# Query parts stored once in DRAM and replicated on load, key parts stored in two orders, with the normalisation moved to the Scalar engine and the output bias added in one pass

A Trainium2 kernel in raw Bass, reviewed for correctness before it was run.

## The reference

~~~python
import numpy as np
import jax
import jax.numpy as jnp
def _softmax(x, axis=-1):
    return jax.nn.softmax(x, axis=axis)
def _gelu(x):
    return jax.nn.gelu(x, approximate=True)
def _silu(x):
    return jax.nn.silu(x)
def _sigmoid(x):
    return jax.nn.sigmoid(x)
def _layernorm(x, axis=-1, eps=1e-05):
    m = jnp.mean(x, axis=axis, keepdims=True)
    v = jnp.var(x, axis=axis, keepdims=True)
    return (x - m) / jnp.sqrt(v + eps)
def _scatter_add(tgt, idx, src, axis=0):
    return tgt.at[idx].add(src)
def _segment_sum(src, seg, n):
    return jax.ops.segment_sum(src, seg, n)
kernel_name = 'mk_prb_d1_jaxref_r8_ab6775'
def setup_inputs(seed: int=0):
    np.random.seed(seed)
    _w = jnp.asarray
    def _L0_attn_setup():
        import jax, jax.numpy as jnp
        import numpy as np
        NUM_HEADS = 16
        PAD_ID = 0.0
        key = jax.random.key(seed)
        ks = jax.random.split(key, 9)
        B, T, C = (2, 256, 128)
        x = jax.random.normal(ks[0], (B, T, C), dtype=jnp.float32)
        lim = (6.0 / (C + C)) ** 0.5
        def w(k):
            return jax.random.uniform(k, (C, C), dtype=jnp.float32, minval=-lim, maxval=lim)
        def b(k):
            return jax.random.uniform(k, (C,), dtype=jnp.float32)
        return {'x': x, 'wq_w': w(ks[1]), 'wq_b': b(ks[2]), 'wk_w': w(ks[3]), 'wk_b': b(ks[4]), 'wv_w': w(ks[5]), 'wv_b': b(ks[6]), 'wo_w': w(ks[7]), 'wo_b': b(ks[8])}
    _L0_attn_in = _L0_attn_setup()
    def _L0_ffn_setup():
        import jax, jax.numpy as jnp
        import numpy as np
        N_EXP = 8
        TOP_K = 2
        CAPACITY_FACTOR = 1.25
        key = jax.random.key(seed)
        ks = jax.random.split(key, 5)
        B, T, D = (4, 128, 128)
        H = 4 * D
        E = N_EXP
        x = jax.random.normal(ks[0], (B, T, D), jnp.float32)
        gate_w = jax.random.normal(ks[1], (D, E), jnp.float32) * 0.02
        c_fc = jax.random.normal(ks[2], (E, D, H), jnp.float32) * 0.02
        fc_bias = jnp.zeros((E, 1, H), jnp.float32)
        c_proj = jax.random.normal(ks[3], (E, H, D), jnp.float32) * 0.02
        proj_bias = jnp.zeros((E, 1, D), jnp.float32)
        return dict(x=x, gate_w=gate_w, c_fc=c_fc, fc_bias=fc_bias, c_proj=c_proj, proj_bias=proj_bias)
    _L0_ffn_in = _L0_ffn_setup()
    _d = {'L0_attn_x': _L0_attn_in['x'], 'L0_attn_wq_w': _L0_attn_in['wq_w'], 'L0_attn_wq_b': _L0_attn_in['wq_b'], 'L0_attn_wk_w': _L0_attn_in['wk_w'], 'L0_attn_wk_b': _L0_attn_in['wk_b'], 'L0_attn_wv_w': _L0_attn_in['wv_w'], 'L0_attn_wv_b': _L0_attn_in['wv_b'], 'L0_attn_wo_w': _L0_attn_in['wo_w'], 'L0_attn_wo_b': _L0_attn_in['wo_b'], 'L0_ffn_gate_w': _L0_ffn_in['gate_w'], 'L0_ffn_c_fc': _L0_ffn_in['c_fc'], 'L0_ffn_fc_bias': _L0_ffn_in['fc_bias'], 'L0_ffn_c_proj': _L0_ffn_in['c_proj'], 'L0_ffn_proj_bias': _L0_ffn_in['proj_bias']}
    _x0 = _d['L0_attn_x']
    _d['L0_attn_x'] = jax.random.normal(jax.random.fold_in(jax.random.key(seed), 1), (8, 512, 128), dtype=_x0.dtype)
    del _x0
    return _d
def reference(L0_attn_x, L0_attn_wq_w, L0_attn_wq_b, L0_attn_wk_w, L0_attn_wk_b, L0_attn_wv_w, L0_attn_wv_b, L0_attn_wo_w, L0_attn_wo_b, L0_ffn_gate_w, L0_ffn_c_fc, L0_ffn_fc_bias, L0_ffn_c_proj, L0_ffn_proj_bias):
    def _L0_attn_ref(x, wq_w, wq_b, wk_w, wk_b, wv_w, wv_b, wo_w, wo_b):
        import jax, jax.numpy as jnp
        import numpy as np
        NUM_HEADS = 16
        PAD_ID = 0.0
        B, T, C = x.shape
        H = NUM_HEADS
        Dh = C // H
        scale = Dh ** (-0.5)
        q = (x @ wq_w.T + wq_b).reshape(B, T, H, Dh)
        k = (x @ wk_w.T + wk_b).reshape(B, T, H, Dh)
        v = (x @ wv_w.T + wv_b).reshape(B, T, H, Dh)
        scores = jnp.einsum('bthd,bshd->bhts', q, k) * scale
        key_mask = (x[:, :, 0] != PAD_ID)[:, None, None, :]
        scores = jnp.where(key_mask, scores, -jnp.inf)
        attn = jax.nn.softmax(scores, axis=-1)
        out = jnp.einsum('bhts,bshd->bthd', attn, v).reshape(B, T, C)
        return out @ wo_w.T + wo_b
    def _L0_ffn_ref(x, gate_w, c_fc, fc_bias, c_proj, proj_bias):
        import jax, jax.numpy as jnp
        import numpy as np
        N_EXP = 8
        TOP_K = 2
        CAPACITY_FACTOR = 1.25
        B, T, D = x.shape
        n = B * T
        E, k = (N_EXP, TOP_K)
        cap = int(CAPACITY_FACTOR * n * k / E)
        xt = x.reshape(n, D)
        logits = xt @ gate_w
        top_logits, top_idx = jax.lax.top_k(logits, k)
        masked = jnp.full_like(logits, -jnp.inf)
        masked = masked.at[jnp.arange(n)[:, None], top_idx].set(top_logits)
        router_probs = jax.nn.softmax(masked, axis=-1)
        exp_mask = jax.nn.one_hot(top_idx, E, dtype=jnp.int32)
        exp_mask = jnp.transpose(exp_mask, (1, 0, 2))
        exp_rank = jnp.cumsum(exp_mask.reshape(k * n, E), axis=0) - 1
        exp_rank = exp_rank.reshape(k, n, E)
        exp_mask = exp_mask * (exp_rank < cap).astype(jnp.int32)
        used_capacity = jnp.sum(exp_mask, axis=(0, 1))
        exp_rank = jnp.sum(exp_mask * exp_rank, axis=-1)
        exp_weights = exp_mask.astype(x.dtype) * router_probs[None]
        rank_oh = jax.nn.one_hot(exp_rank, cap, dtype=x.dtype)
        cb_weight = jnp.einsum('kne,knc->nec', exp_weights, rank_oh)
        sec_mask = (cb_weight != 0).astype(x.dtype)
        exp_batches = jnp.einsum('nec,nd->ecd', sec_mask, xt)
        h = jnp.einsum('ecd,edh->ech', exp_batches, c_fc) + fc_bias
        h = jax.nn.gelu(h, approximate=False)
        exp_out = jnp.einsum('ech,ehd->ecd', h, c_proj) + proj_bias
        out = jnp.einsum('nec,ecd->nd', cb_weight, exp_out)
        return out.reshape(B, T, D)
    x = L0_attn_x
    xn = _layernorm(x, axis=-1)
    x = x + _L0_attn_ref(xn, L0_attn_wq_w, L0_attn_wq_b, L0_attn_wk_w, L0_attn_wk_b, L0_attn_wv_w, L0_attn_wv_b, L0_attn_wo_w, L0_attn_wo_b) + _L0_ffn_ref(xn, L0_ffn_gate_w, L0_ffn_c_fc, L0_ffn_fc_bias, L0_ffn_c_proj, L0_ffn_proj_bias)
    return x
_drawn_inputs = setup_inputs
def setup_inputs(seed=0):
    import zlib
    import numpy as np
    out = dict(_drawn_inputs(seed))
    spreads = {'L0_ffn_fc_bias': (0.0, 0.625), 'L0_ffn_proj_bias': (0.0, 0.1)}
    factors = {'L0_attn_wk_b': 8.0}
    for name, (base, spread) in spreads.items():
        noise = np.random.default_rng([zlib.crc32(name.encode()), seed]).standard_normal(out[name].shape)
        drawn = base * np.exp(spread * noise) if base else spread * noise
        out[name] = jnp.asarray(drawn.astype(out[name].dtype))
    for name, factor in factors.items():
        out[name] = (out[name] * factor).astype(out[name].dtype)
    return out
~~~

## The kernel before

This version passed the check below.

Parts that the change does not touch are left out, as marked.

~~~python
from contextlib import ExitStack
import concourse.bass as bass
from concourse import mybir
from concourse.alu_op_type import AluOpType as ALU
F32 = mybir.dt.float32
F32R = mybir.dt.float32r
I32 = mybir.dt.int32
ACT = mybir.ActivationFunctionType
AX = mybir.AxisListType
P = 128
B, T, C = 8, 512, 128
H, DH = 16, 8
E, TOPK = 8, 2
HID = 4 * C
N = B * T
CAP = int(1.25 * N * TOPK / E)
SLOTS = E * CAP
NT = N // P
TT = T // P
HC = HID // P
ST = CAP // P
SCALE = float(DH) ** -0.5
EPS = 1e-5
MASKED = -float(2 ** 100)
UH = 8
UNITS = H // UH
GROUPS = 2 * TT
GB = UNITS * GROUPS
HALVES = 2 * UNITS
ROWS = 4 * DH
TAIL = 2 * ROWS
MASKROW = TAIL + 4
BIGSLOT = 4.0 * SLOTS
CH = [(0, 512), (512, 512), (1024, 256)]
NCH = len(CH)
KN = TOPK * NT
EXPERTS_FROM, EXPERTS_TO = 2, 6
assert 2 * (EXPERTS_TO - EXPERTS_FROM) == E
N_CONST = 13
WR_DMAS, LOAD_DMAS = 4, 5
ZERO_DMAS, ROW_DMAS = 5, 6
D_FIRST = (GROUPS + 4) * TT
D_TURN = GB * TT + 4
D_EXPERTS = 2 * 2 * NCH
D_EXPERTS_FROM = D_FIRST + EXPERTS_FROM * D_TURN + D_TURN
class Count:
    def __init__(self, base=0):
        self.base, self.local, self.turn, self.per, self.since = base, 0, None, 0, 0
    def enter(self, turn, per):
        self.base, self.local = self.base + self.local, 0
        self.turn, self.per = turn, per
        self.since = 0
    def leave(self, turns):
        assert self.local == self.per, (self.local, self.per)
        self.base, self.local, self.turn = self.base + turns * self.per, 0, None
    def step(self, k=1):
        self.local += k
# ... lines 58 to 60 left out
    def value(self, k=0):
        if self.turn is None:
            return self.least(k)
        return self.turn * self.per + self.least(k)
def build(nc, x, wq, wk, wv, gate, wo, bq, bk, bv, bo, c_fc, fcb, c_proj, pjb, ident_d, prefix_d, keys_d, tail_d, out):
    with ExitStack() as ctx:
        def sb(name, shape, dt=F32):
            return ctx.enter_context(nc.sbuf_tensor(name, shape, dt))
        def ps(name):
            return ctx.enter_context(nc.psum_tensor(name, [P, 512], F32))
        def sem(name):
            return ctx.enter_context(nc.semaphore(name))
        q_stack = nc.dram_tensor("q_stack", [B, H * ROWS, T], F32, kind="Internal").ap()
        k_stack = nc.dram_tensor("k_stack", [B, H * ROWS, T], F32, kind="Internal").ap()
        mask_row = nc.dram_tensor("mask_row", [B, T], F32, kind="Internal").ap()
        slot_x = nc.dram_tensor("slot_x", [SLOTS, C], F32, kind="Internal").ap()
        slot_y = nc.dram_tensor("slot_y", [SLOTS, C], F32, kind="Internal").ap()
        ident = sb("ident", [P, P])
        prefix = sb("prefix", [P, P])
        ones = sb("ones", [P, P])
        keys = sb("keys", [P, 2 * E])
        wq_s, wk_s, wo_s = sb("wq_s", [C, C]), sb("wk_s", [C, C]), sb("wo_s", [C, C])
        wvg_s = sb("wvg_s", [C, C + E])
        bq_s, bk_s = sb("bq_s", [C, 1]), sb("bk_s", [C, 1])
        bv_s, bo_s = sb("bv_s", [P, C]), sb("bo_s", [P, C])
        acc = sb("acc", [P, NT, C])
        xn_all = sb("xn_all", [P, NT, C])
        v_all = sb("v_all", [P, NT, C])
        K = [sb(f"K{u}", [P, UH, T], F32R) for u in range(UNITS)]
        Q = [sb(f"Q{u}", [P, UH // 2, T], F32R) for u in range(UNITS)]
# ... lines 91 to 108 left out
        fcb_s = [sb(f"fcb{q}", [P, HC]) for q in range(2)]
        pjb_s = [sb(f"pjb{q}", [P, C]) for q in range(2)]
        hid_f = hid[:, :, :].rearrange("p a b -> p (a b)")
        parts = {(w, q): hid_f[:, (2 * w + q) * 2 * T:(2 * w + q + 1) * 2 * T].rearrange("p (s t) -> p s t", s=2)
                 for w in range(2) for q in range(2)}
        xst = [xe[:, TT * q:TT * (q + 1), :] for q in range(2)]
        xT = [xeT[:, T * q:T * (q + 1)] for q in range(2)]
        stats = [sb(f"stats{q}", [P, TT, 6]) for q in range(2)]
        mv = [sb(f"mv{q}", [P, TT, 2]) for q in range(2)]
        var = [sb(f"var{q}", [P, TT]) for q in range(2)]
        std = [sb(f"std{q}", [P, TT]) for q in range(2)]
        rstd = [sb(f"rstd{q}", [P, TT]) for q in range(2)]
        mrow = [sb(f"mrow{q}", [1, T], F32R) for q in range(2)]
        logit = sb("logit", [P, NT, E])
        r_eq = sb("r_eq", [P, NT, E])
        r_key = sb("r_key", [P, NT, E])
        top = sb("top", [P, TOPK, NT])
        kmax = sb("kmax", [P, NT])
        hot = sb("hot", [P, KN, E])
        scan = sb("scan", [P, KN, E])
        rank = sb("rank", [P, KN, E])
        keep = sb("keep", [P, KN])
        gap = sb("gap", [P, NT])
        prob = sb("prob", [P, KN])
        wgt = sb("wgt", [P, KN])
# ... lines 134 to 137 left out
        bA = [ps(f"bA{n}") for n in range(4)]
        bD = [ps(f"bD{n}") for n in range(3)]
        bPV = ps("bPV")
        s_const = sem("s_const")
        s_fill = sem("s_fill")
        s_rows = sem("s_rows")
        s_xin = [sem("s_xin0"), sem("s_xin1")]
        s_var = sem("s_var")
        s_std = sem("s_std")
        s_xn = sem("s_xn")
        s_tp = sem("s_tp")
        s_copy = sem("s_copy")
        s_xT = sem("s_xT")
        s_qk = sem("s_qk")
        s_hi = sem("s_hi")
        s_lo = sem("s_lo")
        s_vg = sem("s_vg")
        s_ve = sem("s_ve")
        s_mask = sem("s_mask")
        s_wr = [sem("s_wr0"), sem("s_wr1")]
        s_hot = sem("s_hot")
        s_rank = sem("s_rank")
        s_gap = sem("s_gap")
        s_gexp = sem("s_gexp")
        s_ranks = sem("s_ranks")
# ... lines 163 to 166 left out
        s_chain = sem("s_chain")
        s_load = [[sem(f"s_load{u}{q}") for q in range(2)] for u in range(UNITS)]
        s_st = sem("s_st")
        s_exp = sem("s_exp")
# ... lines 171 to 191 left out
        slot_y_v = slot_y.rearrange("(e s p) c -> e p s c", s=ST, p=P)
        def rows(t, b, k=0, n=TT):
            return t[:, bass.ds(b * TT + k, n), :]
        def wait(eng, s, value):
            if not isinstance(value, int) or value > 0:
                eng.wait_ge(s, value)
# ... lines 198 to 220 left out
        def _(sp):
            def load_x(b, q):
                sp.dma_start(rows(acc, b), rows(x_v, b)).then_inc(s_xin[q], 16)
            load_x(0, 0)
            load_x(1, 1)
            for t, src in ((ident, ident_d), (wq_s, wq), (bq_s, bq), (wk_s, wk), (bk_s, bk)):
                sp.dma_start(t[:], src).then_inc(s_const, 16)
            sp.dma_start(wvg_s[:, 0:C], wv).then_inc(s_const, 16)
            sp.dma_start(wvg_s[:, C:C + E], gate).then_inc(s_const, 16)
            sp.dma_start(bv_s[:], bv.to_broadcast([P, C])).then_inc(s_const, 16)
            sp.dma_start(bo_s[:], bo.to_broadcast([P, C])).then_inc(s_const, 16)
            for t, src in ((tail, tail_d), (prefix, prefix_d), (keys, keys_d), (wo_s, wo)):
                sp.dma_start(t[:], src).then_inc(s_const, 16)
            def write_stacks(b, q):
                sp.wait_ge(s_lo, b * 2 + 2)
                pq = parts[0, q].rearrange("p s t -> p (s t)")
                pk = parts[1, q]
                dq = q_stack[b].rearrange("(c r s) t -> c r (s t)", r=2, s=2)
                dk = k_stack[b].rearrange("(c s) t -> c s t", s=4)
                sp.dma_start(dq, pq[:, None, :].to_broadcast([P, 2, 2 * T])).then_inc(s_wr[q], 16)
                for s in range(2):
                    sp.dma_start(dk[:, 2 * s:2 * s + 2, :], pk[:, s:s + 1, :].to_broadcast([P, 2, T])).then_inc(s_wr[q], 16)
                sp.wait_ge(s_mask, b + 1)
                sp.dma_start(mask_row[bass.ds(b, 1), :], mrow[q][:].bitcast(F32)).then_inc(s_wr[q], 16)
            def step(b, q):
                sp.wait_ge(s_xn, b + 1)
                load_x(b + 2, q)
                if not isinstance(b, int) or b > 0:
                    write_stacks(b - 1, 1 - q)
            step(0, 0)
            with sp.Fori(0, B // 2 - 2) as i:
                for q in range(2):
                    step(i * 2 + q + 1, 1 - q)
            step(B - 3, 1)
            write_stacks(B - 3, 1)
            def load_quad(b, u, q):
                pair0 = u * (UH // 2) + 2 * q
                qs = q_stack[b].rearrange("(pair r) t -> r pair t", r=2 * ROWS)
                ks = k_stack[b].rearrange("(pair e r) t -> e r pair t", e=2, r=ROWS)
                kd = K[u][:, 4 * q:4 * q + 4, :].bitcast(F32).rearrange("p (pair e) t -> p e pair t", e=2)
                sp.dma_start(Q[u][0:2 * ROWS, 2 * q:2 * q + 2, :].bitcast(F32), qs[:, pair0:pair0 + 2, :]).then_inc(s_load[u][q], 16)
                for e in range(2):
                    sp.dma_start(kd[e * ROWS:(e + 1) * ROWS, e, :, :], ks[e, :, pair0:pair0 + 2, :]
                                 ).then_inc(s_load[u][q], 16)
                sp.dma_start(K[u][MASKROW:MASKROW + 1, 4 * q:4 * q + 4, :].bitcast(F32),
                             mask_row[bass.ds(b, 1), None, :].to_broadcast([1, 4, T])).then_inc(s_load[u][q], 16)
                sp.dma_start(Q[u][TAIL:TAIL + 4, 2 * q:2 * q + 2, :].bitcast(F32), zeros4[:].bitcast(F32)).then_inc(s_load[u][q], 16)
            def max_rows(u, q, m):
                sp.wait_ge(s_ne, m + 1)
                for pair in range(2):
                    sp.dma_start(Q[u][TAIL:TAIL + 4, 2 * q + pair, :].bitcast(F32),
                                 nmT[q][4 * pair:4 * pair + 4, :].bitcast(F32)).then_inc(s_nq[q], 16)
            sp.wait_ge(s_rows, ROW_DMAS * 16)
            for q in range(2):
                sp.wait_ge(s_wr[q], (B // 2 - 1) * WR_DMAS * 16)
            for q in range(2):
                load_quad(0, 0, q)
            write_stacks(B - 2, 0)
            for q in range(2):
                load_quad(0, 1, q)
            write_stacks(B - 1, 1)
            for q in range(2):
                sp.wait_ge(s_wr[q], B // 2 * WR_DMAS * 16)
            for q in range(2):
                max_rows(0, q, q)
            def load_rows(e):
                sp.dma_start(xe[:], slot_x_v[e]).then_inc(s_xe, 16)
            def load_experts(b):
                e = b * 2 - 2 * EXPERTS_FROM
                sp.wait_ge(s_put, KN * 16)
                load_rows(e)
                for q in range(2):
                    sp.dma_start(wfc[q][:], c_fc[e + q]).then_inc(s_w[q], 16)
                    sp.dma_start(wpj[q][:], c_pj_v[e + q]).then_inc(s_w[q], 16)
                    sp.dma_start(fcb_s[q][:], fcb[e + q]).then_inc(s_w[q], 16)
                    sp.dma_start(pjb_s[q][:], pjb[e + q].to_broadcast([P, C])).then_inc(s_w[q], 16)
            def experts(b):
                for q in range(2):
# ... lines 299 to 306 left out
            def turn(b, with_experts, last):
# ... lines 308 to 310 left out
                m = b * HALVES + 2
                max_rows(1, 0, m)
                if last:
                    max_rows(1, 1, m + 1)
                    return
                sp.wait_ge(s_st, through + 4 * 4)
                load_quad(b + 1, 0, 0)
                sp.wait_ge(s_st, through + 4 * 8)
                load_quad(b + 1, 0, 1)
                max_rows(1, 1, m + 1)
                sp.wait_ge(s_st, through + 4 * 12)
                load_quad(b + 1, 1, 0)
                max_rows(0, 0, m + 2)
                sp.wait_ge(s_st, through + 4 * 16)
                load_quad(b + 1, 1, 1)
                max_rows(0, 1, m + 3)
                if with_experts:
                    experts(b)
            each_turn(sp, [], turn)
            for b in range(B):
                sp.wait_ge(s_comb, b + 1)
                sp.dma_start(rows(out_v, b), rows(acc, b)).then_inc(s_out, 16)
            sp.wait_ge(s_out, B * 16)
        @block.gpsimd
        def _(pool):
            for t in (K[0], K[1], Q[0], Q[1], zeros4):
                nc.gpsimd.memset(t[:].bitcast(F32), 0.0).then_inc(s_fill, 1)
            pool.wait_ge(s_fill, 5)
            pool.wait_ge(s_const, N_CONST * 16)
            for u in range(UNITS):
                kt = K[u][TAIL:TAIL + 4, :, :].bitcast(F32).rearrange("p (pair e) t -> p e pair t", e=2)
                for e in range(2):
                    pool.dma_start(kt[:, e], tail[0:4, e:e + 1, :].to_broadcast([4, UH // 2, T])).then_inc(s_rows, 16)
                pool.dma_start(Q[u][MASKROW:MASKROW + 1, :, :].bitcast(F32),
                               tail[4:5, 0:1, :].to_broadcast([1, UH // 2, T])).then_inc(s_rows, 16)
            def front(b, q):
                pool.wait_ge(s_xn, b + 1)
                pool.wait_ge(s_xT, b + 1)
                wait(pool, s_wr[q], (b - q) * (WR_DMAS * 16 // 2))
                nc.gpsimd.tensor_tensor(rows(acc, b), rows(acc, b), bo_s[:, None, :].to_broadcast([P, TT, C]), ALU.add)
                nc.gpsimd.tensor_scalar(mrow[q][:], xT[q][0:1, :], 0.0, MASKED, ALU.is_equal, ALU.mult).then_inc(s_mask, 1)
                if not isinstance(b, int) or b > 0:
                    add_bv(b - 1)
            def add_bv(b):
                pool.wait_ge(s_ve, b * 2 + 2)
                nc.gpsimd.tensor_tensor(rows(v_all, b), rows(v_all, b), bv_s[:, None, :].to_broadcast([P, TT, C]), ALU.add)
            each_batch(pool, front)
            add_bv(B - 1)
            per = SLOTS * C // P // ZERO_DMAS
            zeros = v_aug[:].rearrange("p j h c -> p (j h c)")
            assert per == TT * H * 32
            nc.gpsimd.memset(v_aug[:], 0.0).then_inc(s_fill, 1)
            pool.wait_ge(s_fill, 6)
            for h in range(ZERO_DMAS):
                pool.dma_start(slot_x.rearrange("(p h r) c -> h p (r c)", p=P, h=ZERO_DMAS)[h], zeros).then_inc(s_zero, 16)
            pool.wait_ge(s_zero, ZERO_DMAS * 16)
            for q in range(2):
                va = v_aug[:].rearrange("p j (u r) c -> p (j u) r c", u=UNITS)
                nc.gpsimd.memset(va[:, :, 4 * q:4 * q + 4, 16 + q], 1.0).then_inc(s_fill, 1)
            steps = [0]
            def link(ins):
                ins.then_inc(s_slots, 1)
                steps[0] += 1
                pool.wait_ge(s_slots, steps[0])
            pool.wait_ge(s_ranks, 1)
            pool.wait_ge(s_scan, 1)
            flat = [t[:].rearrange("p n e -> p (n e)") for t in (scan, total, rank, hot)]
            link(nc.gpsimd.tensor_tensor(flat[0], flat[0], flat[1], ALU.subtract))
            link(nc.gpsimd.tensor_tensor(flat[2], flat[0], flat[2], ALU.add))
            nc.gpsimd.tensor_tensor(scan[:], hot[:], keys[:, None, E:2 * E].to_broadcast([P, KN, E]), ALU.mult)
            link(nc.gpsimd.tensor_tensor(flat[2], flat[2], flat[3], ALU.mult))
            for half in (4, 2, 1):
                nc.gpsimd.tensor_tensor(rank[:, :, 0:half], rank[:, :, 0:half], rank[:, :, half:2 * half], ALU.add)
                link(nc.gpsimd.tensor_tensor(scan[:, :, 0:half], scan[:, :, 0:half], scan[:, :, half:2 * half], ALU.add))
            r_at, r_base = rank[:, :, 0], scan[:, :, 0]
            link(nc.gpsimd.tensor_scalar(keep[:], r_at, float(CAP), None, ALU.is_lt))
            link(nc.gpsimd.tensor_tensor(slot_f[:], r_at, keep[:], ALU.mult))
            link(nc.gpsimd.tensor_tensor(slot_f[:], slot_f[:], r_base, ALU.add))
            nc.gpsimd.tensor_copy(get_i[:], slot_f[:])
            link(nc.gpsimd.tensor_scalar(put_f[:], keep[:], -BIGSLOT, BIGSLOT, ALU.mult, ALU.add))
            link(nc.gpsimd.tensor_tensor(put_f[:], put_f[:], slot_f[:], ALU.add))
            pool.wait_ge(s_prob, 1)
            nc.gpsimd.tensor_tensor(wgt[:], prob[:], keep[:], ALU.mult)
            link(nc.gpsimd.tensor_copy(put_i[:], put_f[:]))
            pool.wait_ge(s_zero, ZERO_DMAS * 16)
            pool.wait_ge(s_copy, B)
            for k in range(TOPK):
                for n in range(NT):
                    col = k * NT + n
                    pool.indirect_dma_start(slot_x, bass.IndirectOffsetOnAxis(ap=put_i[:, col:col + 1], axis=0),
                                            xn_all[:, n, :], None, bounds_check=SLOTS - 1, oob_is_err=False
                                            ).then_inc(s_put, 16)
            pool.wait_ge(s_slot, E * 16 + 16)
            for b in range(B):
                for k in range(TOPK):
                    for n in range(TT):
                        col = k * NT + b * TT + n
                        pool.indirect_dma_start(gathered(b, k * TT + n), None, slot_y,
                                                bass.IndirectOffsetOnAxis(ap=get_i[:, col:col + 1], axis=0),
                                                bounds_check=SLOTS - 1, oob_is_err=False).then_inc(s_get[b], 16)
            for b in range(B):
                pool.wait_ge(s_get[b], TOPK * TT * 16)
        @block.scalar
        def _(act):
            def high(b, q):
                wait(act, s_wr[q], (b - q) * (WR_DMAS * 16 // 2))
                for w, bias in ((0, bq_s), (1, bk_s)):
                    act.wait_ge(s_qk, b * 2 + w + 1)
                    nc.scalar.activation(parts[w, q][:, 0, :].bitcast(F32R), bA[2 + w][:], ACT.Identity, bias=bias[:]
                                         ).then_inc(s_hi, 1)
            def values(b):
                for h in range(2):
                    act.wait_ge(s_vg, b * 2 + h + 1)
                    pv = bD[h][:, 0:2 * (C + E)].rearrange("p (n c) -> p n c", n=2)
                    nc.scalar.copy(rows(v_all, b, 2 * h, 2), pv[:, :, 0:C])
                    nc.scalar.copy(rows(logit, b, 2 * h, 2), pv[:, :, C:C + E]).then_inc(s_ve, 1)
            def front(b, q):
                act.wait_ge(s_var, b + 1)
                nc.scalar.activation(std[q][:], var[q][:], ACT.Sqrt).then_inc(s_std, 1)
                if not isinstance(b, int) or b > 0:
                    high(b - 1, 1 - q)
                    values(b - 1)
                act.wait_ge(s_tp, b + 1)
                wait(act, s_vg, (b - 1) * 2)
                wait(act, s_mask, b - 1)
                nc.scalar.copy(xT[q], bA[q][:]).then_inc(s_xT, 1)
                nc.scalar.copy(rows(xn_all, b), xst[q]).then_inc(s_copy, 1)
            each_batch(act, front)
            high(B - 1, 1)
            values(B - 1)
            act.wait_ge(s_gap, 1)
            nc.scalar.activation(gap[:], gap[:], ACT.Exp).then_inc(s_gexp, 1)
            act.wait_ge(s_rank, 1)
            nc.scalar.copy(rank[:].rearrange("p n e -> p (n e)"), bD[2][:])
            nc.scalar.copy(total[:].rearrange("p n e -> p (n e)"), bPV[:]).then_inc(s_ranks, 1)
            def maxima(m, q, k):
                act.wait_ge(s_nt, m + 1)
                wait(act, s_nq[q], k * 32)
                nc.scalar.copy(nmT[q][:], bA[0][0:8, :]).then_inc(s_ne, 1)
            def group(b, g, last=False, first=False):
# ... lines 451 to 459 left out
                for h in range(4):
                    act.wait_ge(s_st, n * 4 + h + 1)
                    if h == 0:
                        wait(act, s_pv, n - 1)
                    nc.scalar.activation(probs[:, (g % 2) * 4 + h, :], bA[h][:], ACT.Exp, scale=SCALE).then_inc(s_exp, 1)
            def fill_v(b):
                wait(act, s_pv, b * GB)
                if isinstance(b, int) and b == 0:
                    act.wait_ge(s_fill, 8)
                va = v_aug[:].rearrange("p j (u r) c -> p (j u) r c", u=UNITS)
                vs = rows(v_all, b).rearrange("p j (u r c) -> p (j u) r c", u=UNITS, c=DH)
                for q in range(2):
                    last = nc.scalar.copy(va[:, :, 4 * q:4 * q + 4, DH * q:DH * (q + 1)], vs[:, :, 4 * q:4 * q + 4, :])
                last.then_inc(s_vaug, 1)
            def sums(unit):
                act.wait_ge(s_pv, (unit + 1) * GROUPS)
                nc.scalar.copy(pv_s[:], bPV[:]).then_inc(s_pvo, 1)
            def experts(b):
                for q in range(2):
                    e = b * 2 - 2 * EXPERTS_FROM + q
                    for hc in range(HC):
                        for c, (c0, w) in enumerate(CH):
                            k = hc * NCH + c
                            act.wait_ge(s_up, e * (HC * NCH) + k + 1)
                            nc.scalar.activation(hid[:, hc, c0:c0 + w], bA[k % 4][:, 0:w], ACT.Gelu,
                                                 bias=fcb_s[q][:, hc:hc + 1]).then_inc(s_ge, 1)
            maxima(0, 0, 0)
            for g in range(4):
                group(0, g, first=True)
            def turn(b, with_experts, last):
# ... lines 490 to 496 left out
                if with_experts:
                    experts(b)
            each_turn(act, [], turn)
        @block.vector
        def _(dve):
            chain = [0]
            def link(ins):
                ins.then_inc(s_chain, 1)
                chain[0] += 1
                dve.wait_ge(s_chain, chain[0])
            F = 3
            def norm(b, q):
                dve.wait_ge(s_xin[q], (b - q) * 8 + 16)
                for k in range(TT):
                    last = nc.vector.bn_stats(stats[q][:, k, :], rows(acc, b, k, 1).rearrange("p n c -> p (n c)"))
                last.then_inc(s_chain, 1)
                dve.wait_ge(s_chain, b * F + 1)
                nc.vector.memset(var[q][:], 0.0)
                for k in range(TT):
                    last = nc.vector.bn_aggr(mv[q][:, k, :], stats[q][:, k, :])
                last.then_inc(s_chain, 1)
                dve.wait_ge(s_chain, b * F + 2)
                nc.vector.tensor_scalar(var[q][:], mv[q][:, :, 1], EPS, None, ALU.add).then_inc(s_var, 1)
                dve.wait_ge(s_std, b + 1)
                nc.vector.reciprocal(rstd[q][:], std[q][:]).then_inc(s_chain, 1)
                dve.wait_ge(s_chain, b * F + 3)
                wait(dve, s_tp, b - 1)
                wait(dve, s_copy, b - 1)
                for k in range(TT):
                    last = nc.vector.tensor_scalar(xst[q][:, k, :], rows(acc, b, k, 1).rearrange("p n c -> p (n c)"),
                                                   mv[q][:, k, 0:1], rstd[q][:, k:k + 1], ALU.subtract, ALU.mult)
                last.then_inc(s_xn, 1)
            def late(b, q):
                for w, bias in ((0, bq_s), (1, bk_s)):
                    dve.wait_ge(s_hi, b * 2 + w + 1)
                    nc.vector.scalar_tensor_tensor(out=parts[w, q][:, 1, :].bitcast(F32R), in0=bA[2 + w][:], scalar=bias[:],
                                                   in1=parts[w, q][:, 0, :], op0=ALU.add, op1=ALU.subtract).then_inc(s_lo, 1)
            def front(b, q):
                norm(b, q)
                if not isinstance(b, int) or b > 0:
                    late(b - 1, 1 - q)
            nc.vector.memset(ones[:], 1.0).then_inc(s_slot, 16)
            each_batch(dve, front)
            late(B - 1, 1)
            chain[0] = B * F
            dve.wait_ge(s_const, N_CONST * 16)
            lg = logit[:]
            hot_k = hot[:].rearrange("p (k n) e -> p k n e", k=TOPK)
            wide = [P, NT, E]
            dve.wait_ge(s_ve, 2 * B)
            for k in range(TOPK):
                link(nc.vector.tensor_reduce(top[:, k, :], lg, AX.X, ALU.max))
                link(nc.vector.tensor_tensor(r_eq[:], lg, top[:, k, :, None].to_broadcast(wide), ALU.is_equal))
                link(nc.vector.tensor_tensor(r_key[:], r_eq[:], keys[:, None, 0:E].to_broadcast(wide), ALU.mult))
                link(nc.vector.tensor_reduce(kmax[:], r_key[:], AX.X, ALU.max))
                ins = nc.vector.tensor_tensor(hot_k[:, k], r_key[:], kmax[:, :, None].to_broadcast(wide), ALU.is_equal)
                if k == TOPK - 1:
                    ins.then_inc(s_hot, 1)
                else:
                    link(ins)
                    link(nc.vector.scalar_tensor_tensor(out=lg, in0=hot_k[:, k], scalar=MASKED, in1=lg, op0=ALU.mult,
                                                        op1=ALU.add))
            nc.vector.tensor_tensor(gap[:], top[:, 1, :], top[:, 0, :], ALU.subtract).then_inc(s_gap, 1)
            dve.wait_ge(s_gexp, 1)
            link(nc.vector.tensor_scalar(kmax[:], gap[:], 1.0, None, ALU.add))
            link(nc.vector.reciprocal(prob[:, 0:NT], kmax[:]))
            nc.vector.tensor_tensor(prob[:, NT:KN], prob[:, 0:NT], gap[:], ALU.mult).then_inc(s_prob, 1)
            dve.wait_ge(s_ranks, 1)
            for e in range(E):
                last = nc.vector.tensor_tensor_scan(scan[:, :, e], ones[:, 0:KN], total[:, :, e], 0.0, ALU.mult, ALU.add)
            last.then_inc(s_scan, 1)
            d = Count()
            own = Count()
            own.step(chain[0])
            def chained(ins):
                ins.then_inc(s_chain, 1)
                own.step()
                dve.wait_ge(s_chain, own.value())
            def bank():
                return bD[d.since % 3]
            def take():
                dve.wait_ge(s_d, d.value(1))
            def scores_max(s):
                q, head = (s // 4) % 2, s % 4
                for k in range(TT):
                    take()
                    nc.vector.tensor_reduce(nmax[q][:, k, head:head + 1], bank()[:], AX.X, ALU.max, negate=True
                                            ).then_inc(s_dd, 1)
                    d.step()
                if head == 3:
                    dve.wait_ge(s_dd, d.value())
                    chained(nc.vector.tensor_copy(nmhl[q][:, :, :, 0], nmax[q][:]))
                    nc.vector.tensor_tensor(nmhl[q][:, :, :, 1], nmax[q][:], nmhl[q][:, :, :, 0].bitcast(F32), ALU.subtract
                                            ).then_inc(s_nm, 1)
            def normalise(u):
                take()
                src = bank()[:].rearrange("p (k c) -> p k c", c=P)
                sums = bank()[:].rearrange("p (kg c) -> p kg c", c=32)[:, :, 2 * DH:2 * DH + 2]
                chained(nc.vector.reciprocal(rsum[:].rearrange("p k g q -> p (k g) q"), sums))
                for q in range(2):
                    o = attn[:, :, u * 64 + q * 32:u * 64 + (q + 1) * 32].rearrange("p k (g c) -> p k g c", c=DH)
                    i0 = src.rearrange("p k (g c) -> p k g c", c=32)[:, :, :, DH * q:DH * (q + 1)]
                    last = nc.vector.tensor_tensor(o, i0, rsum[:, :, :, q:q + 1].to_broadcast([P, TT, 4, DH]), ALU.mult)
                last.then_inc(s_dd, 1)
                d.step()
            def take_attnT():
                take()
                nc.vector.tensor_copy(attnT[:], bank()[:]).then_inc(s_dd, 1)
                d.step()
            def take_out(b, done=s_dd):
                take()
                nc.vector.tensor_tensor(rows(acc, b), bank()[:].rearrange("p (k c) -> p k c", c=C), rows(acc, b), ALU.add
                                        ).then_inc(done, 1)
                d.step()
            def experts(b):
                for q in range(2):
                    e = b * 2 - 2 * EXPERTS_FROM + q
                    for (c0, w) in CH:
                        take()
                        nc.vector.tensor_copy(xeT[:, c0:c0 + w], bank()[:, 0:w]).then_inc(s_dd, 1)
                        d.step()
                    dve.wait_ge(s_slot, e * 16 + 16)
                    for (c0, w) in CH:
                        take()
                        k0, nk = c0 // P, w // P
                        nc.vector.tensor_tensor(ye[:, k0:k0 + nk, :], bank()[:, 0:w].rearrange("p (k c) -> p k c", c=C),
                                                pjb_s[q][:, None, :].to_broadcast([P, nk, C]), ALU.add).then_inc(s_dd, 1)
                        d.step()
            def combine(b):
                dve.wait_ge(s_get[b], TOPK * TT * 16)
                for k in range(TOPK):
                    for n in range(TT):
                        t, col = b * TT + n, k * NT + b * TT + n
                        last = nc.vector.scalar_tensor_tensor(out=acc[:, t, :], in0=gathered(b, k * TT + n),
                                                              scalar=wgt[:, col:col + 1], in1=acc[:, t, :], op0=ALU.mult,
                                                              op1=ALU.add)
                    if k == 0 or b == B - 1:
                        chained(last)
# ... lines 635 to 668 left out
        def _(pe):
            def products(b, q):
                pe.wait_ge(s_xT, b + 1)
                for w, weights in ((0, wq_s), (1, wk_s)):
                    wait(pe, s_lo, b * 2 - 1 + w)
                    nc.tensor.matmul(bA[2 + w][:], weights[:], xT[q], start=True, stop=True).then_inc(s_qk, 1)
                for h in range(2):
                    wait(pe, s_ve, b * 2 - 1 + h)
                    for n in range(2):
                        k = 2 * h + n
# ... lines 679 to 681 left out
            def front(b, q):
                if not isinstance(b, int) or b > 0:
                    products(b - 1, 1 - q)
                pe.wait_ge(s_xn, b + 1)
                wait(pe, s_xT, b - 1)
                for k in range(TT):
                    last = nc.tensor.transpose(bA[q][:, k * P:(k + 1) * P], xst[q][:, k, :], ident[:])
                last.then_inc(s_tp, 1)
            pe.wait_ge(s_const, N_CONST * 16)
            each_batch(pe, front)
# ... lines 692 to 708 left out
            def scores_for_max(b, u, s, first, n):
                q = s // 4
                if s % 4 == 0 and first == 0:
                    pe.wait_ge(s_load[u][q], b * (LOAD_DMAS * 16) + LOAD_DMAS * 16)
                for k in range(first, first + n):
                    done(nc.tensor.matmul(free()[:], Q[u][:, s // 2, k * P:(k + 1) * P], K[u][:, s, :], start=True, stop=True))
            def maxima(m, q, n=None):
                pe.wait_ge(s_nm, m + 1)
                if n is not None:
# ... lines 718 to 722 left out
            def scores(b, g, first, n, new_maxima=False):
# ... lines 724 to 726 left out
                for h in range(first, first + n):
                    if h == 0 and g % 4 == 1 and new_maxima:
                        pe.wait_ge(s_ne, b * HALVES + g // 4 + 2)
                    else:
                        wait(pe, s_exp, (b * GB + g) * 4 - 3 + h)
                    nc.tensor.matmul(bA[h][:], K[u][:, 4 * q + h, j * P:(j + 1) * P], Q[u][:, 2 * q + h // 2, :],
                                     start=True, stop=True).then_inc(s_st, 1)
            def with_v(b, g):
# ... lines 735 to 739 left out
                if g % GROUPS == 0:
                    wait(pe, s_pvo, b * UNITS + u)
                for h in range(4):
                    last = nc.tensor.matmul(bPV[32 * h:32 * h + 32, :], v_aug[:, j, u * UH + 4 * q + h, :],
# ... lines 744 to 844 left out
def kernel(L0_attn_x, L0_attn_wq_w, L0_attn_wq_b, L0_attn_wk_w, L0_attn_wk_b, L0_attn_wv_w, L0_attn_wv_b, L0_attn_wo_w,
# ... lines 846 to 856 left out
    ins = {
# ... lines 858 to 867 left out
        "keys": np.tile(keys, (P, 1)),
# ... lines 869 to 872 left out
    for name, a in ins.items():
        a = np.ascontiguousarray(a)
        arrays[f"in_{name}"] = a
        args.append(nc.dram_tensor(f"in_{name}", a.shape, mybir.dt.from_np(a.dtype), kind="ExternalInput").ap())
    out = nc.dram_tensor("out_0", [N, C], F32, kind="ExternalOutput").ap()
# ... lines 878 to 881 left out
~~~

## The change

The high and low parts of the queries and keys are now written to DRAM without replication, the keys additionally in a swapped order. The loads place each part twice in the Q and K tiles, so every head still sums all four high/low products. The normalised activations are produced by ScalarE as `rstd * x + shift`, with VectorE supplying `shift = -mean * rstd`. The per-batch addition of `bo` on GpSimd becomes one addition over all of `acc` before the attention outputs are added, and the first maxima rows are sent before the last wait for the part writes.

~~~diff
--- before.py
+++ after.py
@@ -36,9 +36,9 @@
 KN = TOPK * NT
 EXPERTS_FROM, EXPERTS_TO = 2, 6
 assert 2 * (EXPERTS_TO - EXPERTS_FROM) == E
 N_CONST = 13
-WR_DMAS, LOAD_DMAS = 4, 5
+WR_DMAS, LOAD_DMAS = 5, 8
 ZERO_DMAS, ROW_DMAS = 5, 6
 D_FIRST = (GROUPS + 4) * TT
 D_TURN = GB * TT + 4
 D_EXPERTS = 2 * 2 * NCH
@@ -69,10 +69,10 @@
         def ps(name):
             return ctx.enter_context(nc.psum_tensor(name, [P, 512], F32))
         def sem(name):
             return ctx.enter_context(nc.semaphore(name))
-        q_stack = nc.dram_tensor("q_stack", [B, H * ROWS, T], F32, kind="Internal").ap()
-        k_stack = nc.dram_tensor("k_stack", [B, H * ROWS, T], F32, kind="Internal").ap()
+        q_parts = nc.dram_tensor("q_parts", [B, C, 2, T], F32, kind="Internal").ap()
+        k_parts = nc.dram_tensor("k_parts", [B, 2, C, 2, T], F32, kind="Internal").ap()
         mask_row = nc.dram_tensor("mask_row", [B, T], F32, kind="Internal").ap()
         slot_x = nc.dram_tensor("slot_x", [SLOTS, C], F32, kind="Internal").ap()
         slot_y = nc.dram_tensor("slot_y", [SLOTS, C], F32, kind="Internal").ap()
         ident = sb("ident", [P, P])
@@ -117,8 +117,9 @@
         mv = [sb(f"mv{q}", [P, TT, 2]) for q in range(2)]
         var = [sb(f"var{q}", [P, TT]) for q in range(2)]
         std = [sb(f"std{q}", [P, TT]) for q in range(2)]
         rstd = [sb(f"rstd{q}", [P, TT]) for q in range(2)]
+        shift = [sb(f"shift{q}", [P, TT]) for q in range(2)]
         mrow = [sb(f"mrow{q}", [1, T], F32R) for q in range(2)]
         logit = sb("logit", [P, NT, E])
         r_eq = sb("r_eq", [P, NT, E])
         r_key = sb("r_key", [P, NT, E])
@@ -146,8 +147,10 @@
         s_std = sem("s_std")
         s_xn = sem("s_xn")
         s_tp = sem("s_tp")
         s_copy = sem("s_copy")
+        s_rstd = sem("s_rstd")
+        s_bo = sem("s_bo")
         s_xT = sem("s_xT")
         s_qk = sem("s_qk")
         s_hi = sem("s_hi")
         s_lo = sem("s_lo")
@@ -232,15 +235,12 @@
             for t, src in ((tail, tail_d), (prefix, prefix_d), (keys, keys_d), (wo_s, wo)):
                 sp.dma_start(t[:], src).then_inc(s_const, 16)
             def write_stacks(b, q):
                 sp.wait_ge(s_lo, b * 2 + 2)
-                pq = parts[0, q].rearrange("p s t -> p (s t)")
-                pk = parts[1, q]
-                dq = q_stack[b].rearrange("(c r s) t -> c r (s t)", r=2, s=2)
-                dk = k_stack[b].rearrange("(c s) t -> c s t", s=4)
-                sp.dma_start(dq, pq[:, None, :].to_broadcast([P, 2, 2 * T])).then_inc(s_wr[q], 16)
+                sp.dma_start(q_parts[b], parts[0, q]).then_inc(s_wr[q], 16)
+                sp.dma_start(k_parts[b][0], parts[1, q]).then_inc(s_wr[q], 16)
                 for s in range(2):
-                    sp.dma_start(dk[:, 2 * s:2 * s + 2, :], pk[:, s:s + 1, :].to_broadcast([P, 2, T])).then_inc(s_wr[q], 16)
+                    sp.dma_start(k_parts[b][1, :, s:s + 1, :], parts[1, q][:, 1 - s:2 - s, :]).then_inc(s_wr[q], 16)
                 sp.wait_ge(s_mask, b + 1)
                 sp.dma_start(mask_row[bass.ds(b, 1), :], mrow[q][:].bitcast(F32)).then_inc(s_wr[q], 16)
             def step(b, q):
                 sp.wait_ge(s_xn, b + 1)
@@ -254,15 +254,19 @@
             step(B - 3, 1)
             write_stacks(B - 3, 1)
             def load_quad(b, u, q):
                 pair0 = u * (UH // 2) + 2 * q
-                qs = q_stack[b].rearrange("(pair r) t -> r pair t", r=2 * ROWS)
-                ks = k_stack[b].rearrange("(pair e r) t -> e r pair t", e=2, r=ROWS)
+                qs = q_parts[b].rearrange("(pair c) s t -> (c s) pair t", c=2 * DH)
+                ks = k_parts[b].rearrange("r (pair e c) s t -> r e (c s) pair t", e=2, c=DH)
                 kd = K[u][:, 4 * q:4 * q + 4, :].bitcast(F32).rearrange("p (pair e) t -> p e pair t", e=2)
-                sp.dma_start(Q[u][0:2 * ROWS, 2 * q:2 * q + 2, :].bitcast(F32), qs[:, pair0:pair0 + 2, :]).then_inc(s_load[u][q], 16)
-                for e in range(2):
-                    sp.dma_start(kd[e * ROWS:(e + 1) * ROWS, e, :, :], ks[e, :, pair0:pair0 + 2, :]
+                for r in range(2):
+                    at = r * ROWS
+                    sp.dma_start(Q[u][at:at + ROWS, 2 * q:2 * q + 2, :].bitcast(F32), qs[:, pair0:pair0 + 2, :]
                                  ).then_inc(s_load[u][q], 16)
+                    for e in range(2):
+                        row = at + e * 2 * DH
+                        sp.dma_start(kd[row:row + 2 * DH, e, :, :], ks[r, e, :, pair0:pair0 + 2, :]
+                                     ).then_inc(s_load[u][q], 16)
                 sp.dma_start(K[u][MASKROW:MASKROW + 1, 4 * q:4 * q + 4, :].bitcast(F32),
                              mask_row[bass.ds(b, 1), None, :].to_broadcast([1, 4, T])).then_inc(s_load[u][q], 16)
                 sp.dma_start(Q[u][TAIL:TAIL + 4, 2 * q:2 * q + 2, :].bitcast(F32), zeros4[:].bitcast(F32)).then_inc(s_load[u][q], 16)
             def max_rows(u, q, m):
@@ -279,11 +283,11 @@
             for q in range(2):
                 load_quad(0, 1, q)
             write_stacks(B - 1, 1)
             for q in range(2):
+                max_rows(0, q, q)
+            for q in range(2):
                 sp.wait_ge(s_wr[q], B // 2 * WR_DMAS * 16)
-            for q in range(2):
-                max_rows(0, q, q)
             def load_rows(e):
                 sp.dma_start(xe[:], slot_x_v[e]).then_inc(s_xe, 16)
             def load_experts(b):
                 e = b * 2 - 2 * EXPERTS_FROM
@@ -346,12 +350,11 @@
             def front(b, q):
                 pool.wait_ge(s_xn, b + 1)
                 pool.wait_ge(s_xT, b + 1)
                 wait(pool, s_wr[q], (b - q) * (WR_DMAS * 16 // 2))
-                nc.gpsimd.tensor_tensor(rows(acc, b), rows(acc, b), bo_s[:, None, :].to_broadcast([P, TT, C]), ALU.add)
-                nc.gpsimd.tensor_scalar(mrow[q][:], xT[q][0:1, :], 0.0, MASKED, ALU.is_equal, ALU.mult).then_inc(s_mask, 1)
                 if not isinstance(b, int) or b > 0:
                     add_bv(b - 1)
+                nc.gpsimd.tensor_scalar(mrow[q][:], xT[q][0:1, :], 0.0, MASKED, ALU.is_equal, ALU.mult).then_inc(s_mask, 1)
             def add_bv(b):
                 pool.wait_ge(s_ve, b * 2 + 2)
                 nc.gpsimd.tensor_tensor(rows(v_all, b), rows(v_all, b), bv_s[:, None, :].to_broadcast([P, TT, C]), ALU.add)
             each_batch(pool, front)
@@ -366,8 +369,9 @@
             pool.wait_ge(s_zero, ZERO_DMAS * 16)
             for q in range(2):
                 va = v_aug[:].rearrange("p j (u r) c -> p (j u) r c", u=UNITS)
                 nc.gpsimd.memset(va[:, :, 4 * q:4 * q + 4, 16 + q], 1.0).then_inc(s_fill, 1)
+            nc.gpsimd.tensor_tensor(acc[:], acc[:], bo_s[:, None, :].to_broadcast([P, NT, C]), ALU.add).then_inc(s_bo, 1)
             steps = [0]
             def link(ins):
                 ins.then_inc(s_slots, 1)
                 steps[0] += 1
@@ -426,8 +430,14 @@
                     nc.scalar.copy(rows(logit, b, 2 * h, 2), pv[:, :, C:C + E]).then_inc(s_ve, 1)
             def front(b, q):
                 act.wait_ge(s_var, b + 1)
                 nc.scalar.activation(std[q][:], var[q][:], ACT.Sqrt).then_inc(s_std, 1)
+                act.wait_ge(s_rstd, b + 1)
+                wait(act, s_tp, b - 1)
+                for k in range(TT):
+                    last = nc.scalar.activation(xst[q][:, k, :], rows(acc, b, k, 1).rearrange("p n c -> p (n c)"),
+                                                ACT.Identity, scale=rstd[q][:, k:k + 1], bias=shift[q][:, k:k + 1])
+                last.then_inc(s_xn, 1)
                 if not isinstance(b, int) or b > 0:
                     high(b - 1, 1 - q)
                     values(b - 1)
                 act.wait_ge(s_tp, b + 1)
@@ -519,14 +529,10 @@
                 nc.vector.tensor_scalar(var[q][:], mv[q][:, :, 1], EPS, None, ALU.add).then_inc(s_var, 1)
                 dve.wait_ge(s_std, b + 1)
                 nc.vector.reciprocal(rstd[q][:], std[q][:]).then_inc(s_chain, 1)
                 dve.wait_ge(s_chain, b * F + 3)
-                wait(dve, s_tp, b - 1)
-                wait(dve, s_copy, b - 1)
-                for k in range(TT):
-                    last = nc.vector.tensor_scalar(xst[q][:, k, :], rows(acc, b, k, 1).rearrange("p n c -> p (n c)"),
-                                                   mv[q][:, k, 0:1], rstd[q][:, k:k + 1], ALU.subtract, ALU.mult)
-                last.then_inc(s_xn, 1)
+                nc.vector.scalar_tensor_tensor(out=shift[q][:], in0=mv[q][:, :, 0], scalar=-1.0, in1=rstd[q][:], op0=ALU.mult,
+                                               op1=ALU.mult).then_inc(s_rstd, 1)
             def late(b, q):
                 for w, bias in ((0, bq_s), (1, bk_s)):
                     dve.wait_ge(s_hi, b * 2 + w + 1)
                     nc.vector.scalar_tensor_tensor(out=parts[w, q][:, 1, :].bitcast(F32R), in0=bA[2 + w][:], scalar=bias[:],
@@ -603,8 +609,9 @@
                 take()
                 nc.vector.tensor_copy(attnT[:], bank()[:]).then_inc(s_dd, 1)
                 d.step()
             def take_out(b, done=s_dd):
+                dve.wait_ge(s_bo, 1)
                 take()
                 nc.vector.tensor_tensor(rows(acc, b), bank()[:].rearrange("p (k c) -> p k c", c=C), rows(acc, b), ALU.add
                                         ).then_inc(done, 1)
                 d.step()
~~~

## The check

The check is the build for the chip, then a run in the instruction-level simulator with its race detector on. The run must end, and the outputs must be finite and agree with the reference within bounds. The ways it can end:

A. it passes
B. a data race: two accesses to the same memory (SBUF, PSUM or DRAM) that nothing orders, a PSUM bank conflict among them
C. a semaphore race: a wait that different increments can meet, or an increment or clear that is not ordered with a wait and can change what the wait sees
D. deadlock or hang: instructions wait on each other for ever, whether the build finds the cycle, the simulator stops, or the run times out
E. NaN or inf turns up in an output or on the way
F. wrong values: finite, but they differ from the reference by more than the check allows
G. a read of memory that was never written or still holds another tile's data, or an access out of bounds
H. the build refuses the kernel: no space, an operand or instruction that the hardware rules do not allow, or a check of the builder such as low-precision accumulation
I. the chip stops the program with an error

## The review, before the run

**New row layout, the riskiest value question.**
- Q row `r*32 + c*2 + s` holds part `s` of one of the pair's 16 channels, so head `e` occupies rows `r*32 + e*16` to `+15`.
- K uses `row = at + e * 2 * DH`, the same rows.
- For `r=0` K holds (high, low). For `r=1`, `parts[1, q][:, 1 - s:2 - s, :]` gives (low, high).
- The sums are qh·kh + ql·kl and qh·kl + ql·kh, so all four products are present.
- The other head's rows stay zero from the initial memset, because a given head index always writes the same rows. TAIL and MASKROW do not move.
- `(c s)` merges with stride T, since the stride of `c` is 2T. Both sides of each DMA are [32, 2, 512] or [16, 2, 512].

**DMA counts.**
- `write_stacks` issues 1+1+2+1 = 5 DMAs. `load_quad` issues 2·(1+2)+2 = 8. Both match the constants.
- With b = 2i+q, `(b - q) * (WR_DMAS * 16 // 2)` is 80i, exactly the total of the earlier writes.
- SP's waits are 240 and 320. `s_load` ends at 1024, which `s_put` already reached.
- The DMAs of batch b cannot raise `s_wr` early, because they need `s_lo`. That follows `high(b)`, which itself waited for 80i.

**`max_rows` before the last `s_wr` wait.** It needs only `s_ne`. The 320 wait still precedes every load of batch 1 and later, and also `load_rows`, through which `hid` is reused over `parts`.

**`xst`, now written by ScalarE.**
- The earlier PE reads are closed by `wait(act, s_tp, b - 1)`.
- The later ScalarE copy into `xn_all` waits `s_tp >= b+1`. PE raises that only after `s_xn >= b+1`, so the same-engine read after write is ordered through PE.
- The dropped `s_copy` wait covered the copy of batch b-2. That copy is now earlier on ScalarE itself. It is also before the `s_xn` increment of batch b-1, whose `s_tp` answer ScalarE waits for before writing batch b.

**`rstd`, `shift`, `mv`.**
- `shift` is computed after `dve.wait_ge(s_chain, b * F + 3)`, and `s_rstd` publishes both operands.
- Reuse at b+2 waits `s_xin[q]`, whose DMA SP issues only after `s_xn >= b+1`, when ScalarE has finished reading.
- `s_chain` still gains three per batch, so `chain[0] = B * F` holds.

**Cycles in the front.**
- ScalarE gives `s_std`, VectorE answers with `s_rstd` without needing anything else, and ScalarE gives `s_xn`. PE runs `products(b - 1)` before it needs `s_xn >= b+1`.
- Pool now runs `add_bv(b - 1)` before the mask. It has already waited `s_xT >= b+1`, and ScalarE produces that after `values(b - 1)`, so `s_ve >= 2b` already holds.

**`acc` and `bo`.**
- The single Pool add follows `s_xn >= 8`, so all statistics and normalisation reads are finished.
- VectorE waits `s_bo` in `take_out`. Pool reaches that add without needing any `take_out`, so there is no cycle.
- `combine` needs the expert gathers, which come turns later, after VectorE has passed `s_bo`.

**Numerics.** `x*rstd - mean*rstd` differs from the old form by rounding only. A flipped second expert needs a near tie of about 1e-7 among 4096 tokens, which is unlikely. The VectorE immediate scalar and the per-partition ScalarE scale and bias are legal operands, as the Trainium skill's page "ScalarE: Activation LUTs" describes for the latter.

**Space.** Two [P, 4] tiles and two semaphores are added, and the DRAM tensor of the queries shrinks.

**Least trust.** The ScalarE front deserves the least. It takes over a write that two waits used to protect, and it gains four dynamically addressed reads per batch inside the loop. The ordering closes. What remains is a limit in the builder or an omitted line that depends on the old order.

Chances: A 87%, B 4%, C 1%, D 2%, E 0.5%, F 3%, G 0.5%, H 2%, I 0%.

Forecast: A.

## The result

The version passed the check.

## Which parts matter

Each of these was run through the same check:

- the change without its part at lines 370 to 430 (from `steps = [0]`) of the kernel before: deadlocked ("DeadlockException: Deadlock detected! / simulate(): machine quiescent with 55 timeline(s) still parked — deadlock: /   core 0 I-1227: parked on SemWait { wait: SyncWait { sync_type: semaphore, id: 108, ant_name: Some("s_tp"), wait_mode: sem_ge_imm, wait_value: Some(1), wait_reg: None }, receive_overhead_ns: 8 }")
- the change without its part at lines 523 to 607 (from `wait(dve, s_tp, b - 1)`) of the kernel before: deadlocked ("DeadlockException: Deadlock detected! / simulate(): machine quiescent with 57 timeline(s) still parked — deadlock: /   core 0 I-1228: parked on SemWait { wait: SyncWait { sync_type: semaphore, id: 110, ant_name: Some("s_rstd"), wait_mode: sem_ge_imm, wait_value: Some(1), wait_reg: None }, receive_overhead_ns: 8 }")

## Why

**What the two runs decide.** Both concern the hand-over of `xst`, and both stop at the first batch.

- Without the part at lines 370 to 430, the Pool addition of `bo` and ScalarE's writes of `xst` are missing.
  - In code order, ScalarE's `front` gives `s_std` and goes on to `act.wait_ge(s_tp, b + 1)`. With the added wait on `s_tp` gone, this is the only printed one that asks for 1, at b = 0.
  - PE's `front` at b = 0 first has `pe.wait_ge(s_xn, b + 1)` and only then the transposes that raise `s_tp`.
  - VectorE no longer raises `s_xn`, so PE never transposes and ScalarE parks on `s_tp`, value 1, as reported.
- Without the part at lines 523 to 607, VectorE keeps its old writes of `xst` and never raises `s_rstd`.
  - ScalarE comes to `act.wait_ge(s_rstd, b + 1)` right after `s_std`.
  - It parks there with value 1, which is b = 0.

So the producer of `s_xn` and the producer of `s_rstd` have to move together.

**Why the full hand-over closes.** `shift` is computed after `dve.wait_ge(s_chain, b * F + 3)`, so `s_rstd` publishes both `rstd` and `shift`. VectorE reaches that point after `late(b-2)`, which needs `s_hi` up to 2b-2. ScalarE gave that in `front(b-1)`, so this dependence forms no cycle. The shift instruction raises `s_rstd` and not `s_chain`, so F = 3 still fits. A fourth chain increment per batch would let later waits pass early (not run).

**Reuse of `xst[q]`.** In `front(b-1)` ScalarE already waited for `s_tp >= b`, which covers batch b-2's transposes. It also covers the copy into `xn_all` of batch b-2, because that copy precedes the write whose `s_xn` PE answered. The added `wait(act, s_tp, b - 1)` is therefore implied by an earlier wait, assuming the left-out `each_batch` runs batches in order.

**Counts.** `write_stacks` issues five DMAs and `load_quad` eight. The reuse wait `(b - q) * (WR_DMAS * 16 // 2)` is 80i for b = 2i + q. The load semaphore grows by 128 per batch. A `LOAD_DMAS` left at 5 would have let PE read tiles still being loaded (not run).

**Layout.** For channel c = 8e + c' of a pair, Q row `r*32 + 2c + s` meets K row `at + e * 2 * DH` plus 2c' + s. The first K copy is (high, low). The second is swapped by `1 - s:2 - s`. All four products appear once. Without the swap, two products would be counted twice and the cross terms lost (not run).

**`acc`.** Pool's one addition follows `s_xn >= 8`, when all reads for statistics and normalisation are over. `take_out` waits on `s_bo` before it reads and writes `acc`. Nothing that Pool waits for before that addition depends on `take_out`.

**Pool's new order.** `add_bv(b-1)` needs `s_ve >= 2b`. ScalarE gives that in `values(b-1)`, before the `s_xT` increment that Pool has already waited for. Delaying the mask cannot therefore form a cycle.

**SP's new order.** `max_rows(0, q, q)` itself waits only for `s_ne`. The wait for 320 still precedes the loads of later batches.

**Not settled.** No run isolates the new DRAM layout, the counts, the `s_bo` pair, the Pool order or the moved `max_rows`. For these, the pass shows only that the whole is consistent. The routing result was checked on the inputs of the check only.

## On a chip

The router picks experts from `xn`, whose rounding now comes from ScalarE's scale-and-bias step and a rounded `shift`. The Trainium skill's page "ScalarE: Activation LUTs" says that trn2 applies scale and bias as one fused multiply-add. Nothing shown says whether the simulator rounds the same way, so a near tie between experts could fall differently on a chip.

## The review in hindsight

The forecast was right. The deciding step was following `xst` to its new writer and finding every old reader behind a wait that ScalarE makes, together with the exact counts of 5 and 8 DMAs.

"VectorE answers with `s_rstd` without needing anything else" holds. `late(b-2)`, which needs `s_hi`, stands before `norm(b)` in VectorE's order, and ScalarE gives `s_std` only after `act.wait_ge(s_var, b + 1)`, which `norm(b)` meets.

"The earlier PE reads are closed by `wait(act, s_tp, b - 1)`" is true, but that wait is redundant: `act.wait_ge(s_tp, b + 1)` of the previous batch already implies it.

The figure of about 1e-7 for routing ties was an estimate. The pass does not test it; it shows that the outputs stayed within the bounds on the inputs used.

## What to carry to other kernels

When a write moves from one engine to another, move its completion increment and its operands' publishing semaphore together. The two runs show that leaving out either side stops the kernel at the first batch. A run without a whole part does not show that each wait inside it is needed, so look for an earlier wait of the same engine that already implies it.
